# A change to a kernel

A Trainium2 kernel in raw Bass. Each change is traced through the code before it is run; then its result is given, and at the end why.

## The inputs

From the reference program:

~~~python
kernel_name = 'mk_gps_d1_gnn_r8_8e0326'
~~~

The reference program's inputs, by name, type and shape:

~~~text
x: float32 [384, 1024]
src: int32 [6528]
dst: int32 [6528]
edge_type_5: int32 [6528]
L0_gnn_edge_type_weights: float32 [4]
L0_gnn_wq: float32 [1024, 1024]
L0_gnn_bq: float32 [1024]
L0_gnn_wk: float32 [1024, 1024]
L0_gnn_bk: float32 [1024]
L0_gnn_wv: float32 [1024, 1024]
L0_gnn_bv: float32 [1024]
L0_gnn_wiq: float32 [1024, 1024]
L0_gnn_biq: float32 [1024]
L0_gnn_wik: float32 [1024, 1024]
L0_gnn_bik: float32 [1024]
L0_gnn_wiv: float32 [1024, 1024]
L0_gnn_biv: float32 [1024]
L0_gnn_wo: float32 [1024, 1024]
L0_gnn_bo: float32 [1024]
L0_mix_Wqkv: float32 [1024, 3072]
L0_mix_W1: float32 [64, 64]
L0_mix_b1: float32 [64]
L0_mix_W2: float32 [64, 1]
L0_mix_b2: float32 [1]
L0_mix_Wout: float32 [1024, 1024]
L0_mix_bout: float32 [1024]
L0_ffn_q_node_w: float32 [15, 1024]
L0_ffn_q_node_b: float32 [15]
L0_ffn_q_w1: float32 [16, 1024, 64]
L0_ffn_q_b1: float32 [16, 64]
L0_ffn_q_w2: float32 [16, 64, 1024]
L0_ffn_q_b2: float32 [16, 1024]
L0_ffn_k_node_w: float32 [15, 1024]
L0_ffn_k_node_b: float32 [15]
L0_ffn_k_w1: float32 [16, 1024, 64]
L0_ffn_k_b1: float32 [16, 64]
L0_ffn_k_w2: float32 [16, 64, 1024]
L0_ffn_k_b2: float32 [16, 1024]
L0_ffn_v_node_w: float32 [15, 1024]
L0_ffn_v_node_b: float32 [15]
L0_ffn_v_w1: float32 [16, 1024, 64]
L0_ffn_v_b1: float32 [16, 64]
L0_ffn_v_w2: float32 [16, 64, 1024]
L0_ffn_v_b2: float32 [16, 1024]
~~~

## The kernel

This version passes the check below. Parts that the changes do not touch are left out, as marked.

~~~python
from contextlib import ExitStack
import concourse.bass as bass
from concourse import mybir
F32 = mybir.dt.float32
F32R = mybir.dt.float32r
BF16 = mybir.dt.bfloat16
I32 = mybir.dt.int32
ALU = mybir.AluOpType
ACT = mybir.ActivationFunctionType
AX_X = mybir.AxisListType.X
P = 128
N = 384
D = 1024
NT = N // P
KT = D // P
MB = 256
GROUPS = D // MB
DH = 64
HG = MB // DH
# ... lines 20 to 26 left out
C_BQKV, C_BIQ, C_BIK, C_BIV, C_B1, C_MB1, C_MB2, C_ETW, C_NB = 0, 24, 32, 40, 48, 72, 73, 74, 78
C_ZERO = C_NB + 48
PP = C_ZERO + 2
U_GNN = 6 * GROUPS
# ... lines 31 to 44 left out
class Index:
    def __init__(self, base, it=None, step=0):
        self.base, self.it, self.step = base, it, step
    def __add__(self, k):
        return Index(self.base + k, self.it, self.step)
    def value(self, times=1, plus=0):
        fixed = self.base * times + plus
        return fixed if self.it is None else self.it * (self.step * times) + fixed
    def slot(self, k):
        assert self.step % k == 0
        return self.base % k
    def turn(self, k):
        assert self.step % k == 0
        return Index(self.base // k, self.it, self.step // k)
class Steps:
    def __init__(self, eng, sem):
        self.eng, self.sem, self.n, self.it, self.per = eng, sem, 0, None, 0
    def begin(self, it, per):
        self.base, self.it, self.per = self.n, it, per
    def end(self, turns):
        assert self.n - self.base == self.per, (self.n - self.base, self.per)
        self.n, self.it = self.base + self.per * turns, None
    def done(self, ins):
        self.n += 1
        ins.then_inc(self.sem, 1)
        self.eng.wait_ge(self.sem, self.n if self.it is None else self.it * self.per + self.n)
def fill_of(n):
    late = n.base >= U_FFN
    return Index(2 * n.base + PRE + (LN_FILLS - 2 * GROUPS if late else 0), n.it, 2 * n.step)
T_MIX0 = 0
def t_mix(g, k):
# ... lines 76 to 83 stand in the diff
def pv_mix(g, h):
    return Index(PV_MIX0 + 2 + 6 * g.base + h)
PV_GNN0 = PV_MIX0 + 6 * GROUPS
def pv_gnn(g, h):
    return Index(PV_GNN0 + 4 * g.base + h, g.it, 4 * g.step)
PV_NODE = PV_GNN0 + 4 * GROUPS
PV_SEL = PV_NODE + 2
def s_of(kind, g, h, t):
    return Index((0 if kind == "mix" else 12 * GROUPS) + 12 * g.base + 3 * h + t, g.it, 12 * g.step)
S_FFN0 = 24 * GROUPS
# ... lines 94 to 97 left out
PR = 6
TTR_START = 3.0e38
def program(nc, x, wstream, ecols, pp_in, table, w1m, w2m, bo, bout, nodes, b2, out):
    with ExitStack() as ctx:
        def sb(name, shape, dt):
            return ctx.enter_context(nc.sbuf_tensor(name, shape, dt))
        def region(name, kib, *layouts):
            made = []
            for layout in layouts:
                with ExitStack() as s:
                    made.append([s.enter_context(nc.sbuf_tensor(n, sh, dt)) for n, sh, dt in layout])
            sb(name, [P, int(kib * 256)], F32)
            return made
        def sem(name):
            return ctx.enter_context(nc.semaphore(name))
        ident = sb("ident", [P, P], F32)
# ... lines 114 to 118 left out
        T_X, T_Q, T_K, T_V = 0, KT, 2 * KT, 3 * KT
# ... lines 120 to 148 left out
        (nat,), (o_acc,), (h_hi,), (out_sb,) = region(
            "region_nat", 12, [("nat", [P, NT, D], F32)], [("o_acc", act3, F32)],
            [("h_hi", act3, F32R)],
            [("out_sb", [P, NT, D], F32)])
        (x_sb,), (p_ring, pT_hi, pT_lo), (x1, b2_raw2) = region(
            "region_x", 18, [("x_sb", [P, NT, D], F32)],
            [("p_ring", [P, PR, N], F32), ("pT_hi", [P, NT, N], F32R), ("pT_lo", [P, NT, N], F32R)],
            [("x1", [P, NT, D], F32), ("b2_raw2", [LEAVES, D], F32)])
        b2_raw = [b2_raw01[:, 0, :], b2_raw01[:, 1, :], b2_raw2]
        (mask8,), (w1_raw, w1_hi, w1_lo, hid, w2bd, row_e), (neg_leaf, nsel, h_tmp, dec, lev1, lev2, lev3, sel) = region(
            "region_mask", 7, [("mask8", [P, NT, N], F32)],
            [("w1_raw", [P, 3 * DH], F32), ("w1_hi", [P, 3 * DH], F32R), ("w1_lo", [P, 3 * DH], F32R), ("hid", [P, 2, N], F32),
             ("w2bd", [P, 2, HG], F32), ("row_e", [HG, N], F32)],
            [("neg_leaf", [P, D], BF16), ("nsel", [P, N], BF16), ("h_tmp", [P, N], F32),
             ("dec", [P, NT, 3, LEAVES], F32), ("lev1", [P, NT * 3, 2], F32), ("lev2", [P, NT * 3, 4], F32),
             ("lev3", [P, NT * 3, 8], F32), ("sel", [P, NT * 3, LEAVES], F32)])
        small = sb("small", [P, 160], F32)
        nbias, esum, rsum = small[:, 0:PR], small[:, PR:2 * PR], small[:, 2 * PR:3 * PR]
# ... lines 167 to 176 left out
        t_bank = [bank(f"t_bank{i}") for i in range(2)]
        o_bank = bank("o_bank")
        wo_bank = [s_bank, [t_bank[0], t_bank[1], o_bank]]
        x_in, small_in = [sem(f"x_in{t}") for t in range(NT)], sem("small_in")
        resid_in = sem("resid_in")
        w1_in, b2_in, node_in = sem("w1_in"), sem("b2_in"), sem("node_in")
        table_set, table_in, edge_out = sem("table_set"), sem("table_in"), sem("edge_out")
        raw_in = [sem("raw_in0"), sem("raw_in1")]
        consts_ready = sem("consts_ready")
        w_hi_ready, w_lo_ready, w_lo_pool = sem("w_hi_ready"), sem("w_lo_ready"), sem("w_lo_pool")
        o_half = sem("o_half")
        g_full = sem("g_full")
        g_hi = sem("g_hi")
        g_free = sem("g_free")
        s_full = sem("s_full")
        e_in = sem("e_in")
        e_done = sem("e_done")
        p_ready = sem("p_ready")
        t_full, t_hi = sem("t_full"), sem("t_hi")
        t_free = sem("t_free")
        o_full = sem("o_full")
        o_free = sem("o_free")
        key_ready, key_full, key_free = sem("key_ready"), sem("key_full"), sem("key_free")
        soft_a, soft_v = sem("soft_a"), sem("soft_v")
        ln_v, ln_a = sem("ln_v"), sem("ln_a")
        wo_full, ln_root = sem("wo_full"), sem("ln_root")
        half_ready = sem("half_ready")
# ... lines 204 to 209 stand in the diff
        selT_ready = sem("selT_ready")
        b2_hi_ready, b2_ready = sem("b2_hi_ready"), sem("b2_ready")
        out_ready, out_done = sem("out_ready"), sem("out_done")
        dve_step, act_step, pool_step = sem("dve_step"), sem("act_step"), sem("pool_step")
# ... lines 214 to 235 left out
        def _(pool):
# ... lines 237 to 242 left out
            for a in range(2):
                r = slice(a * DH, (a + 1) * DH)
                pool.dma_start(w1_raw[r, DH:2 * DH], w1m).then_inc(w1_in, 16)
                for m in range(2):
                    pool.dma_start(w2bd[r, m, 2 * m + a:2 * m + a + 1], w2m).then_inc(w1_in, 16)
# ... lines 248 to 280 left out
            pool.wait_ge(g_full, fill_of(Index(mix_v(3) + 1)).value())
            pool.dma_start(mask8[:, :, :], table.rearrange("(t p m) a -> p t (m a)", t=NT, p=P)).then_inc(table_in, 16)
            def split_lo(n):
                pool.wait_ge(w_hi_ready, n + 1)
                nc.gpsimd.tensor_tensor(flat(w_lo[n % 2][:, :, :]), raw[:, n % 2, :], flat(w_hi[n % 2][:, :, :]),
                                        ALU.subtract).then_inc(w_lo_pool, 1)
            def split_mix(c):
                both = slice(2 * c, 2 * c + 2)
                own.done(nc.gpsimd.tensor_copy(oTm_hi[:, both, :], o_acc[:, both, :]))
# ... lines 290 to 296 stand in the diff
                                                   None, ALU.add)
                own.done(last)
                own.done(nc.gpsimd.tensor_copy(oTg_hi[:, both, :], o_acc[:, both, :]))
                nc.gpsimd.tensor_tensor(oTg_lo[:, both, :], o_acc[:, both, :], oTg_hi[:, both, :], ALU.subtract) \
                  .then_inc(split_done, 1)
            pool.wait_ge(o_free, 1 + PV_GNN0)
            pool.wait_ge(g_full, fill_of(Index(U_GNN)).value())
            split_mix(0)
            split_mix(1)
            split_lo(U_GNN + 4)
            split_mix(2)
# ... lines 308 to 319 stand in the diff
            split_gnn(2)
            pool.wait_ge(g_full, fill_of(Index(U_OUT)).value())
            pool.dma_start(node_raw[:, :, :], nodes).then_inc(node_in, 16)
            pool.dma_start(b2_raw01[:, :, :], b2[:, 0:2, :]).then_inc(b2_in, 16)
            pool.wait_ge(o_free, pv_gnn(Index(GROUPS - 1), HG - 1).value(1, 2))
            pool.dma_start(b2_raw2[:, :], b2[:, 2, :]).then_inc(b2_in, 16)
            split_gnn(3)
            pool.wait_ge(e_done, 3 + S_FFN0)
            own.done(nc.gpsimd.memset(neg_leaf[:, :], -BIG))
            own.done(nc.gpsimd.affine_select(out=neg_leaf[:, :], in_=neg_leaf[:, :], compare_op=ALU.is_ge, fill=0.0,
                                             base=0, pattern=[[1, D]], channel_multiplier=-DH))
            nc.gpsimd.affine_select(out=neg_leaf[:, :], in_=neg_leaf[:, :], compare_op=ALU.is_ge, fill=0.0,
                                    base=DH - 1, pattern=[[-1, D]], channel_multiplier=DH).then_inc(leaf_ready, 1)
            nc.gpsimd.memset(nsel[:, :], 0.0).then_inc(leaf_ready, 1)
        @block.scalar
        def _(act):
# ... lines 336 to 338 left out
            def split_hi(n):
                s = n.slot(2)
                act.wait_ge(raw_in[s], n.turn(2).value(16, 16))
                if n.it is None and U_OUT + 6 <= n.base <= U_FFN:
                    act.wait_ge(wo_full, WO_END[n.base - U_OUT - 6])
                elif not (n.it is None and n.base < 2):
                    act.wait_ge(g_full, fill_of(n + -1).value())
                nc.scalar.activation(flat(w_hi[s][:, :, :]), raw[:, s, :], ACT.Copy).then_inc(w_hi_ready, 1)
            def take_T(n, hi, tile, bias, func=ACT.Identity, tiles=(0, 1)):
                for m in tiles:
                    f = fill_of(n) + m
                    act.wait_ge(g_full, f.value(1, 1))
# ... lines 351 to 358 left out
            def take_K(n, m, col):
                act.wait_ge(g_full, (fill_of(n) + m).value(1, 1))
                for a, r in enumerate((low, high)):
                    if col is None:
                        ins = nc.scalar.activation(k_st[r, m, a, :], g_bank[m][r, 0:N], ACT.Copy)
                    else:
                        ins = nc.scalar.activation(k_st[r, m, a, :], g_bank[m][r, 0:N], ACT.Identity,
                                                   bias=pp[r, col + m:col + m + 1])
                ins.then_inc(g_hi, 1)
            def take_Q(n, m, col):
                act.wait_ge(g_full, (fill_of(n) + m).value(1, 1))
                for to_own in (True, False):
                    for a, r in enumerate((low, high)):
                        to = r if to_own else (high, low)[a]
                        if col is None:
                            ins = nc.scalar.activation(q_st[to, m, a, :], g_bank[m][r, 0:N], ACT.Copy)
                        else:
                            ins = nc.scalar.activation(q_st[to, m, a, :], g_bank[m][r, 0:N], ACT.Identity,
                                                       bias=pp[r, col + m:col + m + 1])
                ins.then_inc(g_hi, 1)
# ... lines 379 to 402 left out
            def exps(kind, g, h, tiles=range(NT)):
                for t in tiles:
                    q = s_of(kind, g, h, t)
                    s = q.slot(PR)
                    act.wait_ge(e_in, q.value(1, 1))
                    tile = p_ring[:, s, :]
                    if kind == "gnn":
                        ins = nc.scalar.activation(tile, tile, ACT.Exp, bias=nbias[:, s:s + 1], scale=-1.0,
                                                   accum_out=esum[:, s:s + 1])
                    else:
                        c = HG * t + h
                        ins = nc.scalar.activation(tile, s_bank[q.slot(3)][:, 0:N], ACT.Exp, bias=nbias[:, s:s + 1],
                                                   scale=alpha[:, c:c + 1], accum_out=esum[:, s:s + 1])
                    ins.then_inc(e_done, 1)
            def take_pT(tile_of, tiles=range(NT)):
                for t in tiles:
                    f = tile_of(t)
                    act.wait_ge(t_full, f.value(1, 1))
                    nc.scalar.activation(pT_hi[:, :, t * P:(t + 1) * P],
                                         t_bank[f.slot(2)][:, 0:N].rearrange("p (m n) -> p m n", n=P),
                                         ACT.Copy).then_inc(t_hi, 1)
            def take_o(g, h, o):
                act.wait_ge(o_full, o.value(1, 1))
                to, far = ((low, high), (high, low))[h % 2]
                nc.scalar.activation(o_acc[to, 2 * g.base + h // 2, :], o_bank[far, 0:N], ACT.Copy).then_inc(o_half, 1)
# ... lines 428 to 475 left out
                def tile(t):
                    return t_mix(g, 2 + 3 * h + t)
                take_pT(tile, (0, 1))
                if h < HG - 1:
                    exps("mix", g, h + 1, (0,))
# ... lines 481 to 483 left out
                    exps("mix", g, h + 1, (1, 2))
                take(0)
                take_o(g, h, pv_mix(g, h))
            for gi in range(GROUPS):
                g = Index(gi)
                n = Index(mix_v(gi))
                more = gi < GROUPS - 1
# ... lines 491 to 493 left out
                    exps("mix", g, 0)
# ... lines 495 to 497 left out
                    exps("mix", g, 0)
# ... lines 499 to 517 left out
                if more:
                    hidden(g + 1, 1)
                    split_hi(n + 6)
                    tanh_row(g + 1)
                    take_Q(n + 5, 0, None)
                    exp_row(g + 1)
                    take_alpha(g + 1)
                    take_Q(n + 5, 1, None)
            exps("gnn", Index(0), 0)
# ... lines 527 to 532 stand in the diff
                    return t_gnn(last, HG - 1, t)
# ... lines 534 to 548 stand in the diff
                take_V(n, 1)
                split_hi(n + 2)
# ... lines 551 to 570 stand in the diff
            nc.scalar.activation(flat(node_hi[:, :, :]), flat(node_raw[:, :, :]), ACT.Copy).then_inc(node_hi_ready, 1)
            split_hi(Index(U_OUT + 5))
            split_hi(Index(U_OUT + 6))
            split_hi(Index(U_OUT + 7))
# ... lines 575 to 583 left out
            nc.scalar.activation(h_tmp[0:48, :], s_bank[0][0:48, 0:N], ACT.Copy).then_inc(o_free, 1)
# ... lines 585 to 612 left out
            for t in range(NT):
                q = S_FFN0 + t
                act.wait_ge(e_in, q + 1)
                nc.scalar.activation(pf_ring[:, t, :], s_bank[q % 3][:, 0:N], ACT.Exp, bias=nbias[:, t:t + 1],
                                     scale=FFN_SCALE, accum_out=esum[:, t:t + 1]).then_inc(e_done, 1)
            for t in range(NT):
                act.wait_ge(t_full, T_FFN0 + t + 1)
                nc.scalar.activation(pTf_hi[:, :, t * P:(t + 1) * P],
                                     t_bank[t % 2][:, 0:N].rearrange("p (m n) -> p m n", n=P),
                                     ACT.Copy).then_inc(t_hi, 1)
        @block.vector
        def _(dve):
# ... lines 625 to 628 left out
            def split_lo(n):
                s = n.slot(2)
                dve.wait_ge(w_hi_ready, n.value(1, 1))
                V.tensor_tensor(flat(w_lo[s][:, :, :]), raw[:, s, :], flat(w_hi[s][:, :, :]), ALU.subtract) \
                 .then_inc(w_lo_ready, 1)
# ... lines 634 to 661 left out
            def take_K(n, m, col):
                g_hi_wait(fill_of(n) + m)
                for a, (r, other) in enumerate(((low, high), (high, low))):
                    if col is None:
                        ins = V.tensor_tensor(k_st[other, m, a, :], g_bank[m][r, 0:N], k_st[r, m, a, :], ALU.subtract)
                    else:
                        ins = V.scalar_tensor_tensor(k_st[other, m, a, :], g_bank[m][r, 0:N],
                                                     pp[r, col + m:col + m + 1], k_st[r, m, a, :],
                                                     ALU.add, ALU.subtract)
                ins.then_inc(g_free, 1)
            def take_Q(n, m, col):
                g_hi_wait(fill_of(n) + m)
                for a, r in enumerate((low, high)):
                    if col is None:
                        ins = V.tensor_tensor(q_lo[r, m, a, :], g_bank[m][r, 0:N], q_st[r, m, a, :], ALU.subtract)
                    else:
                        ins = V.scalar_tensor_tensor(q_lo[r, m, a, :], g_bank[m][r, 0:N], pp[r, col + m:col + m + 1],
                                                     q_st[r, m, a, :], ALU.add, ALU.subtract)
                ins.then_inc(g_free, 1)
            def join(g, h, o):
                dve.wait_ge(o_half, o_turn(o))
                r = (low, high)[h % 2]
                k = 2 * g.base + h // 2
                V.tensor_tensor(o_acc[r, k, :], o_bank[r, 0:N], o_acc[r, k, :], ALU.add).then_inc(o_free, 1)
            def norm(src, n, t, chunks):
# ... lines 687 to 692 left out
                V.reciprocal(nmr[:, col], ve[:, col]).then_inc(ln_v, 1)
# ... lines 694 to 699 left out
            def take_norm(fill0, t):
                for j in range(2):
                    g_hi_wait(Index(fill0 + 2 * t + j))
                    at = act_lo[:, 4 * j:4 * j + 4, t * P:(t + 1) * P]
                    V.tensor_tensor(at, g_bank[j][:, :].rearrange("p (k n) -> p k n", n=P),
                                    act_hi[:, 4 * j:4 * j + 4, t * P:(t + 1) * P], ALU.subtract).then_inc(g_free, 1)
            def normalise(ring, q, slot):
                dve.wait_ge(e_done, q.value(1, 4))
                own.done(V.reciprocal(rsum[:, slot:slot + 1], esum[:, slot:slot + 1]))
                V.tensor_scalar(ring[:, slot, :], ring[:, slot, :], rsum[:, slot:slot + 1], None, ALU.mult) \
                 .then_inc(p_ready, 1)
            def maxima(kind, g, h, tiles=range(NT)):
                for t in tiles:
                    q = s_of(kind, g, h, t)
                    s = q.slot(PR)
# ... lines 715 to 721 stand in the diff
                    else:
                        c = HG * t + h
                        own.done(V.reduce_max(nbias[:, s:s + 1], src, AX_X))
                        V.tensor_tensor(nbias[:, s:s + 1], nbias[:, s:s + 1], nalpha[:, c:c + 1], ALU.mult) \
                         .then_inc(e_in, 1)
            def normals(kind, g, h, tiles=range(NT)):
# ... lines 728 to 733 stand in the diff
                    dve.wait_ge(t_hi, f.value(1, 1))
                    cols = slice(t * P, (t + 1) * P)
                    V.tensor_tensor(pT_lo[:, :, cols], t_bank[f.slot(2)][:, 0:N].rearrange("p (m n) -> p m n", n=P),
                                    pT_hi[:, :, cols], ALU.subtract).then_inc(t_free, 1)
            etw = pp[:, C_ETW:C_ETW + 4]
            def key_tile(c):
# ... lines 740 to 747 left out
            def row_max(g):
                dve.wait_ge(t_hi, t_mix(g, 0).value(1, 1))
                V.reduce_max(rowneg[0:HG, :], row_e[:, :], AX_X).then_inc(t_free, 1)
                dve.wait_ge(t_free, t_mix(g, 0).value(1, 3))
                V.tensor_scalar(rowneg[0:HG, :], rowneg[0:HG, :], -0.5, None, ALU.mult).then_inc(row_v, 1)
# ... lines 753 to 757 left out
            def take_alpha(g):
                dve.wait_ge(t_hi, t_mix(g, 1).value(1, 1))
                V.tensor_scalar(nalpha, t_bank[1][:, 0:NT * HG], -1.0, None, ALU.mult).then_inc(t_free, 1)
                dve.wait_ge(t_free, t_mix(g, 1).value(1, 3))
# ... lines 762 to 765 left out
            def add_out(n, half):
                cols = slice((n.base - U_OUT) * MB, (n.base - U_OUT + 1) * MB)
                dve.wait_ge(g_full, (fill_of(n) + half).value(1, 1))
# ... lines 769 to 781 left out
            V.tensor_scalar(halfb2[0:HG, :], pp[0:HG, C_MB2:C_MB2 + 1], 0.5, None, ALU.mult).then_inc(half_ready, 1)
            V.scalar_tensor_tensor(wtmp, etw, -1.0, etw, ALU.mult, ALU.max).then_inc(soft_v, 1)
# ... lines 784 to 820 left out
            for gi in range(GROUPS):
                g = Index(gi)
                n = Index(mix_v(gi))
                more = gi < GROUPS - 1
# ... lines 825 to 849 left out
                    def tile(t):
                        return t_mix(g, 2 + 3 * h + t)
# ... lines 852 to 866 left out
                if more:
                    row_max(g + 1)
                    split_lo(n + 6)
                    take_Q(n + 5, 0, None)
                    row_third(g + 1)
# ... lines 872 to 879 stand in the diff
                more = gi < GROUPS - 1
                def tile(h):
# ... lines 882 to 927 stand in the diff
                    add_out(n + 2, 1)
            def add_wo(c, t):
# ... lines 930 to 932 left out
            split_lo(Index(U_OUT + 3))
# ... lines 934 to 969 left out
            last.then_inc(o_free, 1)
            dve.wait_ge(o_free, 1 + PV_NODE + 2)
# ... lines 972 to 976 left out
            for a in range(1, 4):
                w = 2 ** a
                pair = level[a][:, :, :].rearrange("p q (i c) -> p q i c", c=2)
# ... lines 980 to 984 left out
            def first_linear(f, n, tile):
                split_lo(n + 1)
                for m in range(2):
# ... lines 988 to 994 left out
                    V.tensor_tensor(l2, h_tmp[:, :], h2, ALU.subtract).then_inc(g_free, 1)
# ... lines 996 to 1000 left out
            for f in range(3):
                dve.wait_ge(selT_ready, f + 1)
                V.tensor_scalar(nsel[0:LEAVES, :], o_bank[0:LEAVES, 0:N], -1.0, 1.0, ALU.mult, ALU.add) \
                 .then_inc(o_free, 1)
# ... lines 1005 to 1026 left out
            for t in range(NT):
                q = S_FFN0 + t
                dve.wait_ge(s_full, q + 1)
                own.done(V.reduce_max(nbias[:, t:t + 1], s_bank[q % 3][:, 0:N], AX_X))
                V.tensor_scalar(nbias[:, t:t + 1], nbias[:, t:t + 1], -FFN_SCALE, None, ALU.mult).then_inc(e_in, 1)
                normalise(pf_ring, Index(q), t)
            for t in range(NT):
                dve.wait_ge(t_hi, T_FFN0 + t + 1)
                cols = slice(t * P, (t + 1) * P)
                V.tensor_tensor(pTf_lo[:, :, cols], t_bank[t % 2][:, 0:N].rearrange("p (m n) -> p m n", n=P),
                                pTf_hi[:, :, cols], ALU.subtract).then_inc(t_free, 1)
            for t in range(NT):
                for half in range(2):
                    cols = slice(half * 512, (half + 1) * 512)
                    dve.wait_ge(g_full, fill_of(Index(UNITS)).value() + 2 * t + half + 1)
# ... lines 1042 to 1044 left out
        def _(pe):
# ... lines 1046 to 1051 left out
            def unit_ready(n):
                if n.it is None and n.base in ON_POOL:
                    pe.wait_ge(w_lo_pool, lo_turn(n.base) + 1)
                else:
                    pe.wait_ge(w_lo_ready, n.value(1, lo_turn(n.base) + 1 - n.base))
            def taken(f):
                pe.wait_ge(g_free, f.value(1, 2))
            def gemm_T(n, src_hi, src_lo, k0=0, tiles=(0, 1), after=None, halfway=None, at_start=None,
                       at_end=None, between=None):
                s = n.slot(2)
                for m in tiles:
# ... lines 1063 to 1085 left out
                    last.then_inc(g_full, 1)
            def gemm_N(n, src_hi, src_lo, k0, half, after=None, halfway=None, at_end=None, between=None):
# ... lines 1088 to 1108 left out
                last.then_inc(g_full, 1)
            def norm_T(n, fill0, t):
                pe.wait_ge(ln_a, NT * n + t + 1)
                for j in range(2):
# ... lines 1113 to 1116 left out
                    last.then_inc(g_full, 1)
            def head_scores(kind, g, h):
                m, a = h // 2, h % 2
                for t in range(NT):
                    q = s_of(kind, g, h, t)
                    if kind == "mix" or (g.base, h) == (0, 0):
                        pe.wait_ge(e_done, q.value(1, 1))
                    else:
                        pe.wait_ge(e_in, q.value(1, -2))
                    c = slice(t * P, (t + 1) * P)
                    out = s_bank[q.slot(3)][:, 0:N]
                    mm(out, q_st[:, m, a, c], k_st[:, m, a, :], start=True, stop=False)
                    mm(out, q_lo[:, m, a, c], k_st[:, m, a, :], start=False, stop=True).then_inc(s_full, 1)
# ... lines 1130 to 1136 stand in the diff
                                                   p_ring[:, q.slot(PR), m * P:(m + 1) * P], ident[:, :])
                    last.then_inc(t_full, 1)
            def head_out(h, last_tile, o):
                pe.wait_ge(t_free, last_tile.value(1, 3))
                pe.wait_ge(o_free, o.value(1, 1))
                todo = [(m, p) for m in range(NT) for p in (pT_hi, pT_lo)]
                for c, (m, p) in enumerate(todo):
                    last = mm(o_bank[:, 0:N], v_st[:, m, h, :, :].rearrange("p a d -> p (a d)"), p[:, m, :],
                              start=c == 0, stop=c == len(todo) - 1)
                last.then_inc(o_full, 1)
            def key_tiles(c):
# ... lines 1148 to 1150 left out
                    pe.wait_ge(key_free, c - 2)
                for j in range(min(4, ET - 4 * c)):
                    e = 4 * c + j
# ... lines 1154 to 1159 stand in the diff
                for c, (w, a) in enumerate(todo):
                    last = mm(o_bank[:, 0:N], w[:, (DH, 0)[a]:(DH, 0)[a] + P], k_st[:, m, a, :],
                              start=c == 0, stop=c == len(todo) - 1)
                last.then_inc(o_full, 1)
            def score_row(g):
                pe.wait_ge(o_free, pv_hid(g, 1).value(1, 2))
                pe.wait_ge(t_free, t_mix(g, 0).value(1, 1))
                for m in range(2):
                    last = mm(t_bank[0][0:HG, 0:N], w2bd[:, m, :], hid[:, m, :], start=m == 0, stop=m == 1)
                last.then_inc(t_full, 1)
            def weights_T(g):
                pe.wait_ge(row_v, g.value(2, 2))
                pe.wait_ge(t_free, t_mix(g, 1).value(1, 1))
# ... lines 1173 to 1175 left out
                last.then_inc(t_full, 1)
# ... lines 1177 to 1181 left out
            def in_K(m, k):
                if (m, k) in ((0, 6), (1, 2), (1, 6)):
                    key_tiles(((0, 6), (1, 2), (1, 6)).index((m, k)))
# ... lines 1185 to 1196 left out
            def in_Q(m, k):
                if (m, k) in ((0, 2), (0, 7), (1, 4)):
                    key_tiles(6 + ((0, 2), (0, 7), (1, 4)).index((m, k)))
                if (m, k) == (1, 2):
                    weights_T(first)
# ... lines 1202 to 1207 left out
            for gi in range(GROUPS):
                g = Index(gi)
                n = Index(mix_v(gi))
                more = gi < GROUPS - 1
# ... lines 1212 to 1223 left out
                    def tile(t):
                        return t_mix(g, 2 + 3 * h + t)
# ... lines 1226 to 1229 left out
                            head_T("mix", g, h, tile, (2,))
# ... lines 1231 to 1241 left out
                    head_T("mix", g, h, tile, (0, 1))
# ... lines 1243 to 1247 left out
                if more:
                    def row_half(m, k):
                        if (m, k) == (0, 1):
                            taken(fill_of(n + 3) + 1)
                            hidden_layer(g + 1, 1)
                        if (m, k) == (0, 4):
                            score_row(g + 1)
# ... lines 1255 to 1350 stand in the diff
            pe.wait_ge(split_done, 2 * GROUPS)
            pe.wait_ge(e_done, 3 + S_FFN0)
            ln_fill = fill_of(Index(U_FFN)).value() - LN_FILLS
            def node_scores(c, end):
                for k in range(KT):
                    for a, b in ((node_hi, act_hi), (node_hi, act_lo), (node_lo, act_hi)):
# ... lines 1357 to 1382 left out
            pe.wait_ge(t_free, T_FFN0 + 2)
            pe.wait_ge(o_free, PV_NODE + 1)
# ... lines 1385 to 1392 left out
            wo_tile(1, 1, 2, between=first_norm).then_inc(wo_full, 1)
# ... lines 1394 to 1401 left out
            for f in range(3):
# ... lines 1403 to 1408 left out
                def leaf_tiles():
                    pe.wait_ge(sel_ready, 1)
                    pe.wait_ge(o_free, PV_SEL + f + 1)
# ... lines 1412 to 1415 left out
                for u in range(GROUPS):
                    n = Index(U_FFN + 8 * f + u)
                    def leaf_mask(m, out):
                        if u == 0 and m == 0:
                            pe.wait_ge(o_free, PV_SEL + f + 2)
# ... lines 1421 to 1429 left out
                with pe.Fori(0, 2) as it:
                    for s in range(2):
# ... lines 1432 to 1448 left out
                        else:
                            for half in range(2):
                                gemm_N(n, h_hi, h_lo, 0, half, after=bias_N, at_end=lambda: taken(fill_of(n)))
            end = fill_of(Index(UNITS))
            for t in range(NT):
                q = S_FFN0 + t
                c = slice(t * P, (t + 1) * P)
                pe.wait_ge(e_done, q + 1)
# ... lines 1457 to 1463 stand in the diff
                                               ident[:, :])
                last.then_inc(t_full, 1)
            taken(end)
            for t in range(NT):
                c = slice(t * P, (t + 1) * P)
                pe.wait_ge(t_free, T_FFN0 + t + 3)
                for half in range(2):
# ... lines 1471 to 1473 left out
                    product(g_bank[half][:, :], [((pTf_hi[:, m, c], pTf_lo[:, m, c]),
                                                  (vf_hi[:, m, cols], vf_lo[:, m, cols]))
                                                 for m in range(NT)]).then_inc(g_full, 1)
def kernel(**inputs):
# ... lines 1478 to 1484 left out
    def halves(w):
        return np.ascontiguousarray(w.reshape(2, KT // 2, P, 2, 512).transpose(3, 0, 2, 1, 4)).reshape(4, P, KT * MB)
# ... lines 1487 to 1493 stand in the diff
    mq, mk, mv_ = (units(wqkv[:, i * D:(i + 1) * D]) for i in range(3))
    first = {f: units(arr(f"L0_ffn_{f}_w1").transpose(1, 0, 2).reshape(D, D)) for f in "qkv"}
    second = {f: units(arr(f"L0_ffn_{f}_w2").reshape(D, D)) for f in "qkv"}
    mix = {0: mk[0], U_Q0: mq[0]}
    for g in range(GROUPS):
        mix[mix_v(g)] = mv_[g]
# ... lines 1500 to 1502 left out
        mix[chain_unit(u)] = w
# ... lines 1504 to 1547 left out
~~~

## The check

Each version is built for the chip and then run in the instruction-level simulator with its race detector on. The run must end, and the outputs must be finite and agree with the reference within bounds. A version can fail by a data race, a semaphore race, a deadlock, NaN or inf, wrong values, a read of memory that it has not written, or a refusal by the build. The simulator fills memory that was never written with NaN and refuses most reads of bytes that still belong to an earlier tile.

## Change 1, to the kernel above

~~~diff
--- before.py
+++ after.py
@@ -76,8 +76,10 @@
     return Index(T_MIX0 + 14 * g.base + k, g.it, 14 * g.step)
 T_GNN0 = 14 * GROUPS
 def t_gnn(g, h, t):
-    return Index(T_GNN0 + 12 * g.base + 3 * h + t, g.it, 12 * g.step)
-T_FFN0 = T_GNN0 + 12 * GROUPS
+    return Index(T_GNN0 + 14 * g.base + 3 * h + t + h // 2)
+def t_inv(g, pair):
+    return Index(T_GNN0 + 14 * g.base + 7 * pair + 6)
+T_FFN0 = T_GNN0 + 14 * GROUPS
 PV_MIX0 = 0
 def pv_hid(g, m):
     return Index(PV_MIX0 + 6 * g.base + m)
@@ -204,6 +206,7 @@
         row_v, row_a_sem = sem("row_v"), sem("row_a_sem")
         w1_ready = sem("w1_ready")
         split_done = sem("split_done")
+        inv_ready, scaled = sem("inv_ready"), sem("scaled")
         node_ready, node_hi_ready, sel_ready = sem("node_ready"), sem("node_hi_ready"), sem("sel_ready")
         sel_taken = sem("sel_taken")
         leaf_ready = sem("leaf_ready")
@@ -290,7 +293,7 @@
                 nc.gpsimd.tensor_tensor(oTm_lo[:, both, :], o_acc[:, both, :], oTm_hi[:, both, :],
                                         ALU.subtract).then_inc(split_done, 1)
             def split_gnn(gi):
-                pool.wait_ge(o_free, pv_gnn(Index(gi), HG - 1).value(1, 2))
+                pool.wait_ge(scaled, 2 * (gi + 1))
                 both = slice(2 * gi, 2 * gi + 2)
                 for k in range(2 * gi, 2 * gi + 2):
                     last = nc.gpsimd.tensor_scalar(o_acc[:, k, :], o_acc[:, k, :], pp[:, C_BIV + k:C_BIV + k + 1],
@@ -308,12 +311,11 @@
             split_mix(3)
             for n in (U_GNN + 5, U_GNN + 7, U_GNN + 8, U_GNN + 10, U_GNN + 11):
                 split_lo(n)
-            pool.wait_ge(g_full, fill_of(Index(U_GNN + 10)).value())
+            pool.wait_ge(g_full, fill_of(Index(U_GNN + 11)).value())
             for t in range(NT):
                 pool.dma_start(y_acc[:, t, :], x[t * P:(t + 1) * P, :]).then_inc(resid_in, 16)
             pool.dma_start(bo_b[:, :], bo.partition_broadcast(P)).then_inc(resid_in, 16)
             pool.dma_start(bout_b[:, :], bout.partition_broadcast(P)).then_inc(resid_in, 16)
-            pool.wait_ge(g_full, fill_of(Index(U_GNN + 11)).value())
             split_gnn(0)
             split_lo(U_OUT + 1)
             split_gnn(1)
@@ -527,6 +529,7 @@
             for gi in range(GROUPS + 1):
                 g, last = Index(gi), Index(gi - 1)
                 n = Index(U_GNN + 3 * gi + 2)
+                more = gi < GROUPS - 1
                 def tile(h):
                     return lambda t: t_gnn(g, h, t)
                 def last_tile(t):
@@ -534,15 +537,16 @@
                 if gi:
                     take_pT(last_tile, (0, 1))
                     if gi < GROUPS:
-                        take_Q(n + -1, 1, C_BIQ + 2 * gi)
+                        split_hi(n + 1)
+                        take_K(n + -1, 1, C_BIK + 2 * gi)
                     take_pT(last_tile, (2,))
+                    if gi < GROUPS:
+                        exps("gnn", g, 0)
+                    take_o(last, HG - 1, pv_gnn(last, HG - 1))
+                else:
+                    split_hi(n + 1)
                 if gi == GROUPS:
-                    take_o(last, HG - 1, pv_gnn(last, HG - 1))
                     break
-                split_hi(n + 1)
-                if gi:
-                    exps("gnn", g, 0)
-                    take_o(last, HG - 1, pv_gnn(last, HG - 1))
                 exps("gnn", g, 1)
                 take_V(n, 0)
                 take_pT(tile(0))
@@ -551,20 +555,20 @@
                 act.wait_ge(split_done, gi + 1)
                 take_o(g, 0, pv_gnn(g, 0))
                 take_pT(tile(1), (0, 1))
-                if gi < GROUPS - 1:
-                    take_K(n + 1, 0, C_BIK + 2 * (gi + 1))
+                if more:
+                    take_Q(n + 1, 0, C_BIQ + 2 * (gi + 1))
                 take_pT(tile(1), (2,))
                 exps("gnn", g, 2)
                 take_o(g, 1, pv_gnn(g, 1))
-                if gi < GROUPS - 1:
-                    take_K(n + 1, 1, C_BIK + 2 * (gi + 1))
+                if more:
+                    take_Q(n + 1, 1, C_BIQ + 2 * (gi + 1))
                 split_hi(n + 3)
                 take_pT(tile(2), (0, 1))
                 exps("gnn", g, 3)
                 take_pT(tile(2), (2,))
                 take_o(g, 2, pv_gnn(g, 2))
-                if gi < GROUPS - 1:
-                    take_Q(n + 2, 0, C_BIQ + 2 * (gi + 1))
+                if more:
+                    take_K(n + 2, 0, C_BIK + 2 * (gi + 1))
             split_hi(Index(U_OUT + 3))
             split_hi(Index(U_OUT + 4))
             act.wait_ge(node_in, 16)
@@ -715,7 +719,6 @@
                     dve.wait_ge(s_full, q.value(1, 1))
                     src = s_bank[q.slot(3)][:, 0:N]
                     if kind == "gnn":
-                        V.memset(esum[:, s:s + 1], 0.0)
                         V.tensor_tensor_reduce(out=p_ring[:, s, :], in0=src, in1=mask8[:, t, :], scale=-ATT_SCALE,
                                                scalar=TTR_START, op0=ALU.add, op1=ALU.min,
                                                accum_out=nbias[:, s:s + 1]).then_inc(e_in, 1)
@@ -728,6 +731,16 @@
                 for t in tiles:
                     q = s_of(kind, g, h, t)
                     normalise(p_ring, q, q.slot(PR))
+            def inverse(g, pair):
+                dve.wait_ge(e_done, s_of("gnn", g, 2 * pair + 1, 2).value(1, 4))
+                V.reciprocal(rsum, esum).then_inc(inv_ready, 1)
+            def scale_pair(g, pair):
+                f = t_inv(g, pair)
+                dve.wait_ge(t_full, f.value(1, 1))
+                dve.wait_ge(o_free, pv_gnn(g, 2 * pair + 1).value(1, 2))
+                k = 2 * g.base + pair
+                V.tensor_tensor(o_acc[:, k, :], o_acc[:, k, :], t_bank[f.slot(2)][:, 0:N], ALU.mult) \
+                 .then_inc(scaled, 1)
             def take_pT(tile_of, tiles=range(NT)):
                 for t in tiles:
                     f = tile_of(t)
@@ -872,8 +885,6 @@
                     take_alpha(g + 1)
                     take_Q(n + 5, 1, None)
             dve.wait_ge(table_in, 16)
-            maxima("gnn", Index(0), 0)
-            normals("gnn", Index(0), 0)
             for gi in range(GROUPS + 1):
                 g, last = Index(gi), Index(gi - 1)
                 n = Index(U_GNN + 3 * gi + 2)
@@ -882,46 +893,47 @@
                     return lambda t: t_gnn(g, h, t)
                 def last_tile(t):
                     return t_gnn(last, HG - 1, t)
+                if gi < GROUPS:
+                    maxima("gnn", g, 0)
                 if gi:
                     take_pT(last_tile, (0, 1))
                     if gi < GROUPS:
-                        take_Q(n + -1, 1, C_BIQ + 2 * gi)
-                        maxima("gnn", g, 0)
+                        take_K(n + -1, 1, C_BIK + 2 * gi)
                     take_pT(last_tile, (2,))
+                    if gi < GROUPS:
+                        split_lo(n + 1)
+                    join(last, HG - 1, pv_gnn(last, HG - 1))
+                    scale_pair(last, 1)
+                else:
+                    split_lo(n + 1)
                 if gi == GROUPS:
-                    join(last, HG - 1, pv_gnn(last, HG - 1))
                     break
-                split_lo(n + 1)
-                if gi:
-                    normals("gnn", g, 0)
-                    join(last, HG - 1, pv_gnn(last, HG - 1))
                 maxima("gnn", g, 1)
                 take_V(n, 0)
                 take_pT(tile(0))
-                normals("gnn", g, 1)
                 take_V(n, 1)
+                inverse(g, 0)
                 join(g, 0, pv_gnn(g, 0))
                 take_pT(tile(1), (0, 1))
                 maxima("gnn", g, 2)
                 if more:
-                    take_K(n + 1, 0, C_BIK + 2 * (gi + 1))
+                    take_Q(n + 1, 0, C_BIQ + 2 * (gi + 1))
                 else:
                     dve.wait_ge(resid_in, 16 * (NT + 2))
                     add_out(n + 1, 0)
                 take_pT(tile(1), (2,))
-                normals("gnn", g, 2)
                 join(g, 1, pv_gnn(g, 1))
+                scale_pair(g, 0)
                 maxima("gnn", g, 3)
                 if more:
-                    take_K(n + 1, 1, C_BIK + 2 * (gi + 1))
+                    take_Q(n + 1, 1, C_BIQ + 2 * (gi + 1))
                 else:
                     add_out(n + 1, 1)
-                take_pT(tile(2), (0, 1))
-                normals("gnn", g, 3)
-                take_pT(tile(2), (2,))
+                take_pT(tile(2))
+                inverse(g, 1)
                 join(g, 2, pv_gnn(g, 2))
                 if more:
-                    take_Q(n + 2, 0, C_BIQ + 2 * (gi + 1))
+                    take_K(n + 2, 0, C_BIK + 2 * (gi + 1))
                 else:
                     split_lo(n + 3)
                     add_out(n + 2, 0)
@@ -1130,7 +1142,10 @@
             def head_T(kind, g, h, tile_of, tiles):
                 for t in tiles:
                     q, f = s_of(kind, g, h, t), tile_of(t)
-                    pe.wait_ge(p_ready, q.value(1, 1))
+                    if kind == "mix":
+                        pe.wait_ge(p_ready, q.value(1, 1))
+                    else:
+                        pe.wait_ge(e_done, q.value(1, 4))
                     pe.wait_ge(t_free, f.value(1, 1))
                     for m in range(NT):
                         last = nc.tensor.transpose(t_bank[f.slot(2)][:, m * P:(m + 1) * P],
@@ -1154,6 +1169,14 @@
                     last = nc.tensor.transpose(s_bank[c % 3][:, j * P:(j + 1) * P],
                                                ekey[:, e:e + 1].to_broadcast([P, P]), ident[:, :])
                 last.then_inc(key_full, 1)
+            def inverse_T(g, pair):
+                f = t_inv(g, pair)
+                pe.wait_ge(inv_ready, 2 * g.base + pair + 1)
+                pe.wait_ge(t_free, f.value(1, 1))
+                for t in range(NT):
+                    two = rsum.rearrange("p (a t) -> p a t", t=NT)[:, :, t:t + 1].to_broadcast([P, 2, DH])
+                    last = nc.tensor.transpose(t_bank[f.slot(2)][:, t * P:(t + 1) * P], two, ident[:, :])
+                last.then_inc(t_full, 1)
             def hidden_layer(g, m):
                 pe.wait_ge(o_free, pv_hid(g, m).value(1, 1))
                 todo = [(w, a) for a in range(2) for w in (w1_hi, w1_lo)]
@@ -1255,96 +1278,99 @@
                         if (m, k) == (1, 6):
                             weights_T(g + 1)
                     gemm_T(n + 5, act_hi, act_lo, T_X, between=row_half)
+            def last_head(g, *tiles):
+                head_T("gnn", g, HG - 1, lambda t: t_gnn(g, HG - 1, t), tiles)
+            def last_out(g):
+                head_out(HG - 1, t_gnn(g, HG - 1, 2), pv_gnn(g, HG - 1))
+                inverse_T(g, 1)
             for gi in range(GROUPS):
                 g, last = Index(gi), Index(gi - 1)
                 n = Index(U_GNN + 3 * gi + 2)
-                more = gi < GROUPS - 1
                 def T(h, *tiles):
                     head_T("gnn", g, h, lambda t: t_gnn(g, h, t), tiles)
-                def last_T(*tiles):
-                    head_T("gnn", last, HG - 1, lambda t: t_gnn(last, HG - 1, t), tiles)
                 def out(h):
                     head_out(h, t_gnn(g, h, 2), pv_gnn(g, h))
                 def in_V0(t, k):
-                    if gi and (t, k) == (0, 7):
-                        last_T(2)
-                    if (t, k) == (1, 1):
+                    if gi and (t, k) == (0, 4):
+                        last_head(last, 2)
+                    if gi and (t, k) == (1, 3):
+                        last_out(last)
+                    if (t, k) == (1, 6):
                         head_scores("gnn", g, 1)
-                    if gi and (t, k) == (1, 5):
-                        head_out(HG - 1, t_gnn(last, HG - 1, 2), pv_gnn(last, HG - 1))
                 def in_V1(t, k):
-                    if k == 3:
+                    if k == 4:
                         T(0, 2)
                 if gi:
-                    last_T(0, 1)
+                    last_head(last, 0, 1)
                 else:
                     taken(fill_of(Index(chain_unit(11))) + 1)
                 gemm_N(n, act_hi, act_lo, T_V, 0, between=in_V0)
                 T(0, 0, 1)
                 gemm_N(n, act_hi, act_lo, T_V, 1, between=in_V1)
-                def first_out():
-                    taken(fill_of(n + 1))
-                    out(0)
-                if more:
-                    def in_K(m, k):
-                        if (m, k) == (0, 2):
-                            first_out()
-                        if (m, k) == (0, 4):
-                            T(1, 0, 1)
-                        if (m, k) == (0, 6):
-                            head_scores("gnn", g, 2)
-                        if (m, k) == (1, 0):
-                            T(1, 2)
-                        if (m, k) == (1, 4):
-                            out(1)
-                        if (m, k) == (1, 6):
-                            head_scores("gnn", g, 3)
-                    def in_Q(m, k):
-                        if (m, k) == (0, 0):
-                            T(2, 0, 1)
-                        if (m, k) == (0, 3):
-                            T(2, 2)
-                        if (m, k) == (0, 7):
-                            out(2)
-                        if (m, k) == (1, 6):
-                            taken(fill_of(n + 2) + 1)
-                            head_scores("gnn", g + 1, 0)
-                    gemm_T(n + 1, act_hi, act_lo, T_K, between=in_K)
-                    gemm_T(n + 2, act_hi, act_lo, T_Q, between=in_Q)
+                def in_Q(m, k):
+                    if (m, k) == (0, 2):
+                        taken(fill_of(n + 1))
+                        out(0)
+                    if (m, k) == (0, 5):
+                        T(1, 0, 1)
+                    if (m, k) == (0, 7):
+                        head_scores("gnn", g, 2)
+                    if (m, k) == (1, 0):
+                        T(1, 2)
+                    if (m, k) == (1, 4):
+                        out(1)
+                        inverse_T(g, 0)
+                    if (m, k) == (1, 6):
+                        head_scores("gnn", g, 3)
+                def in_K(m, k):
+                    if (m, k) == (0, 1):
+                        T(2, 0, 1)
+                    if (m, k) == (0, 4):
+                        T(2, 2)
+                    if (m, k) == (0, 7):
+                        out(2)
+                    if (m, k) == (1, 5):
+                        taken(fill_of(n + 2) + 1)
+                        head_scores("gnn", g + 1, 0)
+                def in_W0(t, k):
+                    if (t, k) == (0, 3):
+                        taken(fill_of(n + 1))
+                        out(0)
+                    if (t, k) == (0, 6):
+                        T(1, 0, 1)
+                    if (t, k) == (1, 1):
+                        head_scores("gnn", g, 2)
+                    if (t, k) == (1, 4):
+                        T(1, 2)
+                    if (t, k) == (2, 1):
+                        out(1)
+                        inverse_T(g, 0)
+                    if (t, k) == (2, 6):
+                        head_scores("gnn", g, 3)
+                def in_W1(t, k):
+                    if (t, k) == (0, 2):
+                        T(2, 0, 1)
+                    if (t, k) == (0, 6):
+                        T(2, 2)
+                    if (t, k) == (1, 2):
+                        out(2)
+                if gi < GROUPS - 1:
+                    gemm_T(n + 1, act_hi, act_lo, T_Q, between=in_Q)
+                    gemm_T(n + 2, act_hi, act_lo, T_K, between=in_K)
                 else:
-                    def in_W0(t, k):
-                        if (t, k) == (0, 3):
-                            first_out()
-                        if (t, k) == (0, 6):
-                            T(1, 0, 1)
-                        if (t, k) == (1, 1):
-                            head_scores("gnn", g, 2)
-                        if (t, k) == (1, 4):
-                            T(1, 2)
-                        if (t, k) == (2, 1):
-                            out(1)
-                        if (t, k) == (2, 6):
-                            head_scores("gnn", g, 3)
-                    def in_W1(t, k):
-                        if (t, k) == (0, 2):
-                            T(2, 0, 1)
-                        if (t, k) == (0, 6):
-                            T(2, 2)
-                        if (t, k) == (1, 2):
-                            out(2)
                     pe.wait_ge(split_done, GROUPS)
                     for half in range(2):
                         gemm_N(n + 1, oTm_hi, oTm_lo, 0, half, between=in_W0)
                     for half in range(2):
                         gemm_N(n + 2, oTm_hi, oTm_lo, 0, half, between=in_W1)
             def in_W2(t, k):
-                last = Index(GROUPS - 1)
+                g = Index(GROUPS - 1)
                 if (t, k) == (0, 0):
-                    head_T("gnn", last, HG - 1, lambda t: t_gnn(last, HG - 1, t), (0, 1))
+                    last_head(g, 0, 1)
                 if (t, k) == (0, 5):
-                    head_T("gnn", last, HG - 1, lambda t: t_gnn(last, HG - 1, t), (2,))
+                    last_head(g, 2)
                 if (t, k) == (1, 2):
-                    head_out(HG - 1, t_gnn(last, HG - 1, 2), pv_gnn(last, HG - 1))
+                    last_out(g)
             for u in (2, 3):
                 for half in range(2):
                     gemm_N(Index(U_OUT + u), oTm_hi, oTm_lo, 0, half, between=in_W2 if u == 2 else None)
@@ -1457,7 +1483,7 @@
                 product(s_bank[q % 3][:, 0:N], [((qf_hi[:, k, c], qf_lo[:, k, c]), (kf_hi[:, k, :], kf_lo[:, k, :]))
                                                 for k in range(KT)]).then_inc(s_full, 1)
             for t in range(NT):
-                pe.wait_ge(p_ready, S_FFN0 + t + 1)
+                pe.wait_ge(p_ready, 12 * GROUPS + t + 1)
                 pe.wait_ge(t_free, T_FFN0 + t + 1)
                 for m in range(NT):
                     last = nc.tensor.transpose(t_bank[t % 2][:, m * P:(m + 1) * P], pf_ring[:, t, m * P:(m + 1) * P],
@@ -1487,7 +1513,7 @@
     def rows(w):
         return np.ascontiguousarray(w.reshape(-1, P).T)
     def grouped(k, q, v):
-        return [m[g] for g in range(GROUPS) for m in (k, q, v)]
+        return [m[g] for g in range(GROUPS) for m in ((q, k, v) if g else (k, q, v))]
     gnn = {k: arr("L0_gnn_" + k) for k in ("wq", "wk", "wv", "wiq", "wik", "wiv", "wo")}
     t = {k: units(w.T) for k, w in gnn.items()}
     wqkv = arr("L0_mix_Wqkv")
~~~

### Trace

**Step 1, the hunks in order.**
- `t_gnn` gets 14 fills per group instead of 12. `t_inv` names two extra fills of `t_bank`, and `T_FFN0` moves from 26·GROUPS to 28·GROUPS.
- New semaphores `inv_ready` and `scaled`.
- Pool `split_gnn` waits on `scaled` instead of `o_free`. The `U_GNN + 11` wait now precedes the residual DMAs.
- ACT gnn loop: Q and K swap places, and `split_hi` is reordered.
- DVE `maxima` loses the `esum` memset.
- DVE gains `inverse` (writes `rsum`) and `scale_pair` (reads a `t_bank`, rewrites `o_acc`).
- DVE gnn loop: `normals` goes, `maxima(g, 0)` moves to the top, and the two new helpers come in.
- PE `head_T` waits on `e_done` for gnn. `inverse_T` fills a `t_bank`.
- PE gnn loop is rebuilt with the new callbacks.
- The FFN `p_ready` target becomes `12 * GROUPS + t + 1`.
- The host orders units q, k, v for g > 0.

**Step 2, numbering.** GROUPS = 1024/256 = 4, so `T_GNN0` = 56. For g = 0, heads 0 and 1 are fills 56..61. `t_inv(0, 0)` is 62. Heads 2 and 3 are 63..68, and `t_inv(0, 1)` is 69. Group 1 starts at 70. The fills tile the range without a gap or overlap, and `T_FFN0` = 112. Banks alternate by fill parity, and 62 is in `t_bank[0]`.

**Step 3, does the new `head_T` wait prove that exp is finished?** `normalise` in the passing code waits `e_done` at `q.value(1, 4)` before it reads `esum` for q. The same number now guards the transpose. It is the exp of q itself, so the unnormalised tile is complete.

**Step 4, can `esum` lack initialisation?** The mix branch and the FFN loop use `accum_out=esum[...]` with no memset in the printed lines. The printed FFN loop has `reduce_max`, `tensor_scalar`, `normalise` and nothing that clears. The accumulator output is therefore relied on as an overwrite.

**Step 5, is `esum` or `rsum` overwritten too early?** Slots are q mod 6: heads 0 and 1 take 0..5, heads 2 and 3 take 0..5 again. `inverse(g, 0)` waits for head 1, tile 2. ACT writes slots 0..2 for head 2 only after `e_in` from `maxima("gnn", g, 2)`, which DVE issues after `inverse(g, 0)` in its strict FIFO. `rsum` is rewritten by `inverse(g, 1)` after `scale_pair(g, 0)`, whose `dve.wait_ge(t_full, f.value(1, 1))` follows the PE read. Both orders hold.

**Step 6, `p_ring` and `nbias` reuse.** `maxima(g, 2)` writes slots 0..2 after `take_pT(tile(0))`. `maxima(g, 3)` writes 3..5 after `take_pT(tile(1), (2,))`. `maxima(g+1, 0)` follows `take_pT(tile(2))`, and `maxima(g+1, 1)` follows the last head's `take_pT`. Each reuse follows a wait on the transposed tile.

**Step 7, the operand of `inverse_T`.** `rsum` viewed as (a t) gives slot 3a + t, where a is the head parity. Each value is repeated 64 times, giving 128 output partitions in the order of `o_acc`, even head low and odd head high. All are fp32. The input is a 3-D pattern; whether the builder's transpose takes it is not printed, though `key_tiles` already transposes a broadcast column. A small refusal risk remains.

**Step 8, `scale_pair`.** It waits `o_free` at o + 2, the number the former `split_gnn` used after the same join. So the same-engine read of `o_acc` is ordered; the DRAIN alone would not make it safe. Its counts are 2g+1 and 2g+2, which match the Pool wait `2 * (gi + 1)`. One tensor input lies in PSUM, and that is legal.

**Step 9, who releases fill 62?** In `row_max`, fill f's release is followed by a wait on `t_free` at f + 3, so `t_free` stands at f + 3 once f is freed. PE waits f + 1 before filling f, and so needs fill f − 2 freed. After fills 56..61, `t_free` = 64. `inverse_T(0, 0)` needs 63 and passes, and then `t_full` = 63. `scale_pair(0, 0)` reads the bank and ends in `.then_inc(scaled, 1)`. No `t_free` increment follows. `t_free` stays at 64.

**Step 10, who raises `t_hi` for fill 62?** `t_hi` rises once per fill: `row_max` waits t_mix + 1, and ACT's `take_pT` ends in `.then_inc(t_hi, 1)`. After fill 61 it is 62. ACT never handles fill 62, since its gnn loop calls `take_pT` only for head tiles. The loop bodies of both engines are fully printed, apart from helpers such as `take_V`, whose bodies are partly left out and which also served the old, exact numbering.

**Step 11, head 2 by hand.**
- PE `T(2, 0, 1)`, t = 0: f = 63, needs `t_free` ≥ 64. It passes, and `t_full` = 64.
- ACT `take_pT(tile(2), (0, 1))`, t = 0: needs `t_full` ≥ 64. It passes, and `t_hi` becomes 63.
- DVE `take_pT(tile(2))`, t = 0: `dve.wait_ge(t_hi, f.value(1, 1))` needs 64. It has 63 and stops.
- PE, t = 1: f = 64, needs `t_free` ≥ 65. Only DVE's release of 63 could give that. It stops at 64.
- ACT, t = 1: needs `t_full` ≥ 65. It stops at 64.

DVE waits on ACT, ACT on PE and PE on DVE. No other printed increment of `t_hi` or `t_free` is pending.

**Step 12, could slack in the counts hide this?** A surplus in `t_hi` would have let the old `take_pT` read a tile before ACT had written it, so none is likely. Even with a spare `t_hi`, `out(2)` waits `t_free` ≥ 65 + 3 = 68, while the releases through fill 65 give 67. The second counter closes the cycle by itself.

**Step 13, remaining places.** The FFN `p_ready` target of 48 + t + 1 matches 48 mix normalisations with no gnn ones. `grouped` gives k, q, v for group 0 and q, k, v afterwards, which agrees with `gemm_T(n + 1, ..., T_Q)` and then T_K. The Pool wait only moves earlier in Pool's own order. No fault is found here.

**Step 14, weighing.** The hang in group 0 at head 2 comes on every schedule, before any output exists. The transpose's 3-D operand is only a possible refusal. The expected result is a deadlock: the fill numbering counts the inverse fills, while neither `t_hi` nor `t_free` does.

Verdict before the run: it deadlocks (chance of passing: 4 in 100).

### Result

The version was refused by the build.

~~~text
AssertionError: matmul: the stationary operand (lhsT) lowers to [[160, 128], [3, 2], [0, 64]], which must be a [K, M] pattern with exactly one free dimension (got 3 dims including the partition dim); slice or rearrange lhsT so its free dims merge (the compiler back end: "RHS AP can only have one free dimension")
  line 1358, in _: gemm_T(n + 1, act_hi, act_lo, T_Q, between=in_Q)
  line 1095, in gemm_T: between(m, k)
  line 1322, in in_Q: inverse_T(g, 0)
  line 1178, in inverse_T: last = nc.tensor.transpose(t_bank[f.slot(2)][:, t * P:(t + 1) * P], two, ident[:, :])
~~~

## Trying a fix

The message refuses the stationary operand of `inverse_T`: [160, 128] is the `small` row over 128 partitions, [3, 2] is the head parity `a`, and [0, 64] is the `DH` repeat. Steps 3 and 0 cannot merge into one free dimension. `key_tiles` passes because it broadcasts one column only. Step 7 left this open as a risk. Each head's column needs its own 64-wide transpose into its own half of the bank, which needs no new SBUF. The build never reached the numbering fault of steps 9 to 12. Fill 62 needs a `t_free` release in `scale_pair`, on which Pool can also wait. ACT never takes inverse fills, so DVE's `t_hi` targets, the FFN one included, must leave them out.

~~~diff
--- before.py
+++ after.py
@@ -207,5 +207,5 @@
         w1_ready = sem("w1_ready")
         split_done = sem("split_done")
-        inv_ready, scaled = sem("inv_ready"), sem("scaled")
+        inv_ready = sem("inv_ready")
         node_ready, node_hi_ready, sel_ready = sem("node_ready"), sem("node_hi_ready"), sem("sel_ready")
         sel_taken = sem("sel_taken")
@@ -294,5 +294,5 @@
                                         ALU.subtract).then_inc(split_done, 1)
             def split_gnn(gi):
-                pool.wait_ge(scaled, 2 * (gi + 1))
+                pool.wait_ge(t_free, t_inv(Index(gi), 1).value(1, 3))
                 both = slice(2 * gi, 2 * gi + 2)
                 for k in range(2 * gi, 2 * gi + 2):
@@ -741,9 +741,9 @@
                 k = 2 * g.base + pair
                 V.tensor_tensor(o_acc[:, k, :], o_acc[:, k, :], t_bank[f.slot(2)][:, 0:N], ALU.mult) \
-                 .then_inc(scaled, 1)
+                 .then_inc(t_free, 1)
             def take_pT(tile_of, tiles=range(NT)):
                 for t in tiles:
                     f = tile_of(t)
-                    dve.wait_ge(t_hi, f.value(1, 1))
+                    dve.wait_ge(t_hi, (f + -(max(f.base - T_GNN0, 0) // 7)).value(1, 1))
                     cols = slice(t * P, (t + 1) * P)
                     V.tensor_tensor(pT_lo[:, :, cols], t_bank[f.slot(2)][:, 0:N].rearrange("p (m n) -> p m n", n=P),
@@ -1044,5 +1044,5 @@
                 normalise(pf_ring, Index(q), t)
             for t in range(NT):
-                dve.wait_ge(t_hi, T_FFN0 + t + 1)
+                dve.wait_ge(t_hi, T_GNN0 + 12 * GROUPS + t + 1)
                 cols = slice(t * P, (t + 1) * P)
                 V.tensor_tensor(pTf_lo[:, :, cols], t_bank[t % 2][:, 0:N].rearrange("p (m n) -> p m n", n=P),
@@ -1175,6 +1175,8 @@
                 pe.wait_ge(t_free, f.value(1, 1))
                 for t in range(NT):
-                    two = rsum.rearrange("p (a t) -> p a t", t=NT)[:, :, t:t + 1].to_broadcast([P, 2, DH])
-                    last = nc.tensor.transpose(t_bank[f.slot(2)][:, t * P:(t + 1) * P], two, ident[:, :])
+                    for a in range(2):
+                        c = NT * a + t
+                        last = nc.tensor.transpose(t_bank[f.slot(2)][a * DH:(a + 1) * DH, t * P:(t + 1) * P],
+                                                   rsum[:, c:c + 1].to_broadcast([P, DH]), ident[:, :])
                 last.then_inc(t_full, 1)
             def hidden_layer(g, m):
~~~

Each operand now has one free dimension, [0, 64], and the six transposes fill the same 128 by 384 values. Fill 62 raises `t_free` to 65, so fill 64 may start, and DVE asks 63 of `t_hi` for fill 63. After fill 111 `t_free` stands at `T_FFN0 + 2`, as the PE wait expects. The risks are an output that starts at partition 64, a left-out `t_hi` wait, and another ordering fault in the rebuilt loops; none outweighs the matching counts. Chance of passing: 77 in 100.

The patched version was refused by the build.

~~~text
DOES NOT COMPILE: (Matmult: I-6263)Source Kernel "kernel:"File "kernel.py",line 1179 [INTERNAL_ERROR] [NCC_IBIR151] PSUM partition on transpose matrix multiplication outputs must be 0, got partition 64 instead!
[cut]
~~~

### A second try, on top of the first

The run shows that the lowering fault is gone but the first patch fell short: its own transposes with `a` = 1 write partitions 64 to 127 of `t_bank`, and the message requires a transpose output to begin at partition 0 (the rest is cut). The output can be 128 partitions from one transpose, if the operand holds both heads' 64-fold repeats in 128 adjacent columns. A step-3, step-0 view cannot, so DVE has to write the repeats out before `inv_ready`. Space exists: `mask8` takes 3 * 384 * 4 = 4608 bytes of the 7168 in `region_mask`, and a 3 by 128 fp32 tile adds 1536, making 6144. The copies need a wait after the reciprocal. `inverse(g, 1)` rewrites the tile only after the `t_full` wait in `scale_pair(g, 0)`.

~~~diff
--- before.py
+++ after.py
@@ -158,6 +158,6 @@
             [("x1", [P, NT, D], F32), ("b2_raw2", [LEAVES, D], F32)])
         b2_raw = [b2_raw01[:, 0, :], b2_raw01[:, 1, :], b2_raw2]
-        (mask8,), (w1_raw, w1_hi, w1_lo, hid, w2bd, row_e), (neg_leaf, nsel, h_tmp, dec, lev1, lev2, lev3, sel) = region(
-            "region_mask", 7, [("mask8", [P, NT, N], F32)],
+        (mask8, inv_b), (w1_raw, w1_hi, w1_lo, hid, w2bd, row_e), (neg_leaf, nsel, h_tmp, dec, lev1, lev2, lev3, sel) = region(
+            "region_mask", 7, [("mask8", [P, NT, N], F32), ("inv_b", [P, NT, P], F32)],
             [("w1_raw", [P, 3 * DH], F32), ("w1_hi", [P, 3 * DH], F32R), ("w1_lo", [P, 3 * DH], F32R), ("hid", [P, 2, N], F32),
              ("w2bd", [P, 2, HG], F32), ("row_e", [HG, N], F32)],
@@ -734,5 +734,9 @@
             def inverse(g, pair):
                 dve.wait_ge(e_done, s_of("gnn", g, 2 * pair + 1, 2).value(1, 4))
-                V.reciprocal(rsum, esum).then_inc(inv_ready, 1)
+                own.done(V.reciprocal(rsum, esum))
+                for t in range(NT):
+                    two = rsum.rearrange("p (a t) -> p a t", t=NT)[:, :, t:t + 1].to_broadcast([P, 2, DH])
+                    last = V.tensor_copy(inv_b[:, t, :].rearrange("p (a d) -> p a d", d=DH), two)
+                last.then_inc(inv_ready, 1)
             def scale_pair(g, pair):
                 f = t_inv(g, pair)
@@ -1175,8 +1179,6 @@
                 pe.wait_ge(t_free, f.value(1, 1))
                 for t in range(NT):
-                    for a in range(2):
-                        c = NT * a + t
-                        last = nc.tensor.transpose(t_bank[f.slot(2)][a * DH:(a + 1) * DH, t * P:(t + 1) * P],
-                                                   rsum[:, c:c + 1].to_broadcast([P, DH]), ident[:, :])
+                    last = nc.tensor.transpose(t_bank[f.slot(2)][:, t * P:(t + 1) * P], inv_b[:, t, :],
+                                               ident[:, :])
                 last.then_inc(t_full, 1)
             def hidden_layer(g, m):
~~~

The transpose now has a contiguous 128-column operand and an output over partitions 0 to 127, a form that `head_T` already builds with. `inv_b` overlaps `hid` and `row_e`, whose mix readers finish before the first inverse, and later `dec` and its neighbours, which are likely written by DVE after the last transpose. The simulator has not yet tried the counter repairs or the rebuilt loops, so a left-out wait or a race remains the main risk. Chance of passing: 77 in 100.

The patched version passed the check.

The pass confirms the materialised operand and the `t_free` and `t_hi` counts together; no run tested either alone, and nothing ran on a chip. The patch cures the fault, for DVE copies and 1536 bytes a partition of the region already reserved; `scaled` goes, but Pool still waits for the same multiplies.

"Each head's column needs its own 64-wide transpose" is false: one transpose serves both heads. `inv_b` overlaps `w2bd` too. That the mix readers finish first, and that `dec` and its neighbours are written only after the last inverse, rests partly on left-out lines.

## Why change 1 failed

The deciding rule comes from the first message: outside DoubleRow, a stationary operand must have exactly one free dimension once its dimensions are merged. Two with counts above 1 merge only if the outer step equals the inner step times its count, and here 3 is not 0 * 64. The Trainium skill's TensorE page gives a transpose as `out = in.T @ identity`, which makes the data that operand. The second message adds a rule for the output's first partition. Before the change DVE normalised `p_ring` itself, so no reciprocal was transposed.

On a chip. The build refuses this version, so no program exists and nothing reaches a chip.

The trace in hindsight. Step 7 failed. It had the right layout, "slot 3a + t" with each value repeated 64 times, but left it as "A small refusal risk remains". It never wrote out steps and counts. It took comfort from `key_tiles`, whose operand `ekey[:, e:e + 1].to_broadcast([P, P])` has a single step of 0 with count 128, a contrast that was printed.

Step 14 then ranked the hang first, although a refusal at build comes before any wait is executed.

Steps 9 to 12 recount correctly: `t_hi` stands at 63 where DVE waits for 64, and `out(2)` asks 68 of 67. No run showed that hang, because the build refused change 1 and the first try then mended both counters. The patched version keeps `t_free` exact through `scale_pair` and takes the inverse fills out of DVE's `t_hi` targets.

To carry over. When a change feeds a rearranged or broadcast view to TensorE as the stationary operand, which for a transpose is its input, write out its step and count pairs and, outside DoubleRow, test that all free dimensions merge into one. For an fp32 transpose, check too that the output starts at partition 0. Do this before tracing semaphores, since a build refusal comes first.
